# A change to a kernel

A Trainium2 kernel in raw Bass. Each change is traced through the code before it is run; then its result is given, and at the end why.

## The inputs

From the reference program:

~~~python
kernel_name = 'mk_early_fusion_d1_tok_img768_r4_188ae3'
~~~

The reference program's inputs, by name, type and shape:

~~~text
x: float32 [8, 3, 112, 112]
txt: float32 [8, 128, 192]
L0_tok_W: float32 [768, 192]
L0_tok_b: float32 [192]
L0_tok_positions: float32 [1, 192, 14, 14]
L0_tok_cls_embedding: float32 [1, 1, 192]
L0_attn_e: float32 [2, 512, 192]
L0_attn_p: float32 [2, 512, 192]
L0_attn_ln_w: float32 [192]
L0_attn_W_qk: float32 [12, 192]
L0_attn_W_o: float32 [192, 2304]
L0_attn_wte: float32 [50257, 192]
L0_ffn_gate_w: float32 [192, 16]
L0_ffn_gate_b: float32 [16]
L0_ffn_bias: float32 [16]
L0_ffn_Wu: float32 [16, 192, 128]
L0_ffn_bu: float32 [16, 128]
L0_ffn_Wg: float32 [16, 192, 128]
L0_ffn_bg: float32 [16, 128]
L0_ffn_Wd: float32 [16, 128, 192]
L0_ffn_bd: float32 [16, 192]
L0_ffn_sWu: float32 [192, 128]
L0_ffn_sbu: float32 [128]
L0_ffn_sWg: float32 [192, 128]
L0_ffn_sbg: float32 [128]
L0_ffn_sWd: float32 [128, 192]
L0_ffn_sbd: float32 [192]
~~~

## The kernel

This version passes the check below. Parts that the changes do not touch are left out, as marked.

~~~python
from contextlib import ExitStack
import concourse.bass as bass
from concourse import mybir
F32 = mybir.dt.float32
F32R = mybir.dt.float32r
BF16 = mybir.dt.bfloat16
ALU = mybir.AluOpType
ACT = mybir.ActivationFunctionType
AX = mybir.AxisListType
P = 128
EPS = 1e-5
MASKED = -1e30
# ... lines 13 to 24 left out
def early_fusion_kernel(nc, x, txt, tok_W, tok_b, tok_pos, tok_cls, ln_w, W_qk, W_o, wte,
                        gate_w, gate_b, bias, Wu, bu, Wg, bg, Wd, bd, sWu, sbu, sWg, sbg, sWd, sbd, out):
    B, C, HI, WI = x.shape
    NTXT, E = txt.shape[1:]
    PS = 16
    G = HI // PS
    NIMG = 1 + G * G
    S = NIMG + NTXT
    TAIL = S - P
    NH = W_qk.shape[0]
    EB = E - P
    V = wte.shape[0]
    NE = Wu.shape[0]
    HID = Wu.shape[2]
    PAIRS = B // 2
    GRP = 4
    UPB = NH // GRP
    UPP = 2 * UPB
    SP = P + 64
    CW = 2 * S
    TT = 2 * TAIL
    COLS = [(0, P), (CW - P, P), (P, TT)]
    NCH = NH * E // P
    SCALE = float(E) ** -0.5
# ... lines 49 to 54 stand in the diff
    WREST = V - P * WROWS
    assert TAIL <= 64 and EB == 64 and HID == P and WROWS == WR * NCHUNK and NH == GRP * UPB
    assert PAIRS == 4 and PATCH == 48 and G * G <= 64
    NT = 3 * PAIRS
    TG = NE // 2
    TOPK = 4
    ROUTE = 2.5
    NW = NE + 1
    with ExitStack() as ctx:
        def sb(name, shape, dt=F32):
            return ctx.enter_context(nc.sbuf_tensor(name, shape, dt))
        def sem(name):
            return ctx.enter_context(nc.semaphore(name))
        bank = [ctx.enter_context(nc.psum_tensor(f"bank{n}", [P, 512], F32)) for n in range(8)]
        ident = sb("ident", [P, P])
        identb = sb("identb", [P, P], BF16)
        cmask = sb("cmask", [P, P], BF16)
        tmask = sb("tmask", [P, 64], BF16)
        mhalf = sb("mhalf", [P, 4])
# ... lines 74 to 81 left out
        wtok = sb("wtok", [2 * PATCH, HALF, E])
        tokb = sb("tokb", [P, 2])
        posr = sb("posr", [P, 2, 4 * G * G])
        posx = sb("posx", [P, 2, P])
        postab = sb("postab", [P, E])
        area_a = sb("area_a", [P, 2 * NH * SP])
        area_b = sb("area_b", [P, 2 * NH * SP])
        def part_of(area, at, *shape):
            n = 1
            for d in shape[1:]:
                n *= d
            names = "abcd"[:len(shape) - 1]
# ... lines 94 to 100 stand in the diff
        lnw = sb("lnw", [P, E])
        gwa = sb("gwa", [P, NE])
        gwb = sb("gwb", [64, NE])
        gbb = sb("gbb", [P, NE])
        rbias = sb("rbias", [P, NE])
        bdx = sb("bdx", [NW, E])
        hin = sb("hin", [P, B, 2, E])
        htail = sb("htail", [P, PAIRS, E])
        R = sb("R", [P, NT, E])
        z = sb("z", [P, 2, 2, E])
        st = sb("st", [P, 4, 6])
        mv = sb("mv", [P, 4, 2])
        pause = sb("pause", [P, 1])
        ve = sb("ve", [P, 4])
        rs = sb("rs", [P, 4])
        xn = sb("xn", [P, 2, 2, E])
        xa = sb("xa", [P, 2, SP])
        xb = sb("xb", [P, 2, SP])
        qa = part_of(area_a, 0, P, 2, 3, NH, 64)
        qb = part_of(area_b, 0, P, 2, 3, NH, 64)
        nmax = sb("nmax", [P, 2, 6])
        psums = sb("psums", [P, 2, 6])
        rsum = sb("rsum", [P, 6])
        pm = sb("pm", [P, 2, GRP, P])
        pt = sb("pt", [P, 2, 2, S])
        pT0 = sb("pT0", [P, GRP, S])
        pT1 = sb("pT1", [P, GRP, TAIL])
# ... lines 128 to 134 stand in the diff
        cbc = sb("cbc", [P, E])
        fa = part_of(area_a, 0, P, PAIRS, CW)
        fb = part_of(area_a, PAIRS * CW, P, PAIRS, CW)
        xf = hin[:].rearrange("p b c e -> p (b c e)").rearrange("p (i t e) -> p i t e", i=PAIRS, t=3)
        lg = sb("lg", [P, NT, NE])
        mx = sb("mx", [P, NT])
        sc = sb("sc", [P, NT, NE])
        sel = sb("sel", [P, NT, NE])
        gs = sb("gs", [P, NT, TG])
        top8 = sb("top8", [P, NT, 8])
        above = sb("above", [P, NT, NE])
        tied = sb("tied", [P, NT, NE])
# ... lines 147 to 170 left out
        s_const = sem("s_const")
        s_x = [sem(f"s_x{i}") for i in range(PAIRS)]
        s_shift = sem("s_shift")
        s_tokw = sem("s_tokw")
        s_pos = sem("s_pos")
        s_wo = sem("s_wo")
        s_small = sem("s_small")
# ... lines 178 to 180 left out
        s_posx = sem("s_posx")
        s_posps = sem("s_posps")
        s_embps = sem("s_embps")
        s_hin = sem("s_hin")
        s_wops = sem("s_wops")
        s_woT = sem("s_woT")
        s_wqps = sem("s_wqps")
        s_w2 = sem("s_w2")
        s_pad = sem("s_pad")
        var_ready = sem("var_ready")
        rstd_ready = sem("rstd_ready")
# ... lines 192 to 213 left out
        proj_read = sem("proj_read")
        wte_in = [sem("wte_in_even"), sem("wte_in_odd")]
        wbar_ready = sem("wbar_ready")
# ... lines 217 to 239 left out
        wal_ready = sem("wal_ready")
        wbs_ready = sem("wbs_ready")
        up_ready = sem("up_ready")
        gt_ready = sem("gt_ready")
        silu_ready = sem("silu_ready")
        hid_ready = sem("hid_ready")
        down_done = sem("down_done")
        acc_done = sem("acc_done")
        out_done = sem("out_done")
        dve_own = sem("dve_own")
        pool_own = sem("pool_own")
        WLOADS = 6
# ... lines 252 to 263 stand in the diff
            def text_in(n, b0, b1):
                sp.dma_start(hin[NIMG:P, b0:b1, 0, :], txt[b0:b1, 0:TM, :].rearrange("b t e -> t b e")).then_inc(s_text[n], 16)
                sp.dma_start(hin[0:TAIL, b0:b1, 1, :], txt[b0:b1, TM:NTXT, :].rearrange("b t e -> t b e")).then_inc(s_text[n], 16)
            image_in(sp, 0)
            sp.wait_ge(s_zero, 1)
            text_in(0, 0, 2)
            sp.dma_start(hin[NIMG - 1:NIMG, :, 0, :], tok_cls[0].rearrange("a (c e) -> a c e", c=1)
                         .broadcast_to([1, B, E])).then_inc(s_text[0], 16)
            for b in range(2, B, 2):
                image_in(sp, b)
            text_in(1, 2, B)
# ... lines 275 to 286 stand in the diff
            sp.dma_start(rbias[:], bias.rearrange("(a e) -> a e", a=1).broadcast_to([P, NE])).then_inc(s_small2, 16)
            sp.dma_start(bdx[0:NE, :], bd).then_inc(s_small2, 16)
            sp.dma_start(bdx[NE:NW, :], sbd.rearrange("(a e) -> a e", a=1)).then_inc(s_small2, 16)
            def load_in(slot, up, gt):
                for c, w in enumerate((up, gt)):
                    sp.dma_start(wra[:, slot, c, :], w[0:P, :]).then_inc(w_in[slot], 16)
                    sp.dma_start(wrb[0:64, slot, c, :], w[P:E, :]).then_inc(w_in[slot], 16)
                    sp.dma_start(wrb[64:P, slot, c, :], w[P:E, :]).then_inc(w_in[slot], 16)
            def load_down(slot, dn, b1, b2):
                sp.dma_start(wdn[:, slot, :], dn).then_inc(wd_in[slot], 16)
                sp.dma_start(bcol[:, slot, 0:1], b1).then_inc(wd_in[slot], 16)
                sp.dma_start(bcol[:, slot, 1:2], b2).then_inc(wd_in[slot], 16)
# ... lines 299 to 324 left out
            for i in range(PAIRS):
                sp.wait_ge(bias_added, (3 * i + 2) // 2 + 1)
                both, main = slice(2 * i, 2 * i + 2), slice(3 * i, 3 * i + 2)
                sp.dma_start(out[both, 1:NIMG, :].rearrange("b t e -> t b e"), R[0:NIMG - 1, main, :]).then_inc(out_done, 16)
                sp.dma_start(out[both, NIMG:P, :].rearrange("b t e -> t b e"), R[NIMG:P, main, :]).then_inc(out_done, 16)
            sp.wait_ge(out_done, 16 * 5 * PAIRS)
        @block.gpsimd
        def _(pool):
            own = Tally(pool_own)
            wte_v = wte[0:P * WROWS, :].rearrange("(p c r) e -> c p r e", p=P, r=WR)
            own.mark(pool.memset(ident[:], 0.0))
            own.mark(pool.memset(cmask[:], 0.0))
# ... lines 337 to 341 left out
            own.mark(pool.affine_select(out=ident[:], in_=ident[:], compare_op=ALU.not_equal, fill=1.0,
                                        base=0, pattern=[[-1, P]], channel_multiplier=1))
            own.mark(pool.affine_select(out=cmask[:], in_=cmask[:], compare_op=ALU.is_ge, fill=MASKED,
# ... lines 345 to 348 left out
            own.mark(pool.affine_select(out=cmask[:], in_=cmask[:], compare_op=ALU.not_equal, fill=MASKED,
                                        base=-(NIMG - 1), pattern=[[0, P]], channel_multiplier=1))
            pool.wait_ge(pool_own, own.at)
            own.mark(pool.memset(cmask[:, NIMG - 1:NIMG], 0.0))
# ... lines 353 to 360 left out
            own.mark(pool.memset(mhalf[:], -0.5))
# ... lines 362 to 365 left out
            pool.wait_ge(pool_own, own.at)
            own.mark(pool.affine_select(out=shift[:, 0:1], in_=shift[:, 0:1], compare_op=ALU.is_ge, fill=1.0,
                                        base=-(NIMG - 1), pattern=[[0, 1]], channel_multiplier=1))
            own.mark(pool.affine_select(out=shift[:, 1:2], in_=shift[:, 1:2], compare_op=ALU.is_ge, fill=float(TAIL),
                                        base=-TAIL, pattern=[[0, 1]], channel_multiplier=1))
            pool.wait_ge(pool_own, own.at)
            own.mark(pool.affine_select(out=shift[:, 0:1], in_=shift[:, 0:1], compare_op=ALU.not_equal,
                                        fill=-float(NIMG - 1), base=-(NIMG - 1), pattern=[[0, 1]], channel_multiplier=1))
            own.mark(pool.tensor_copy(identb[:], ident[:]))
            own.mark(pool.tensor_copy(nregf[:], nregi[:]))
            pool.wait_ge(pool_own, own.at)
# ... lines 377 to 382 stand in the diff
                    pool.wait_ge(wte_in[side], 16 * (c // 2))
                    pool.dma_start(wacc[:, side], wte_v[c], accum_op=ALU.add,
# ... lines 385 to 407 stand in the diff
            pool.dma_start(wacc[:, 0], wacc[:, 1], accum_op=ALU.add,
                           max_dma_last_dim=4 * WR * E // 2).then_inc(wte_fold, 16)
            def x_lows(i):
                pool.wait_ge(xfT_act, 2 * i + 2)
                pool.tensor_tensor(xal[:, i], fa[:, i], xah[:, i].bitcast(F32), ALU.subtract).then_inc(x_low, 1)
                pool.wait_ge(xfT_dve, 2 * i + 2)
                pool.tensor_tensor(xbl[:, i], fb[:, i], xbh[:, i].bitcast(F32), ALU.subtract).then_inc(x_low, 1)
            for i in range(PAIRS - 1):
                rstd(3, PAIRS + i + 1)
            x_lows(0)
            x_lows(1)
# ... lines 419 to 423 left out
            rstd(3, 2 * PAIRS)
            x_lows(2)
            x_lows(3)
            w_low(1, 1)
            with pool.Fori(0, NE // 2 - 1) as j:
                w_low(0, 2 * j + 2)
                w_low(1, 2 * j + 3)
            w_low(0, NE)
        @block.scalar
        def _(act):
            for g in range(2):
                src = tok_W.rearrange("(q g k) e -> g q k e", g=2, k=HALF)[g]
# ... lines 436 to 445 stand in the diff
                image_in(act, b)
            def turn_out(b, bt):
                act.wait_ge(xnT_psum, bt + 1)
                act.activation(xa[:, b, :], bank[7][:, 0:SP], ACT.Copy).then_inc(xnT_ready, 1)
                act.activation(xb[0:64, b, :], bank[7][0:64, SP:2 * SP], ACT.Copy).then_inc(xnT_ready, 1)
            def exps(u, U):
                sl = u % 2
                act.wait_ge(max_main, U + 1)
                for j in range(GRP):
                    last = act.activation(pm[:, sl, j, :], bank[0][:, j * P:(j + 1) * P], ACT.Exp,
                                          bias=nmax[:, sl, j:j + 1], accum_out=psums[:, sl, j:j + 1])
# ... lines 457 to 462 left out
            def prob_out(u, U):
                act.wait_ge(turned_main, U + 1)
                at = 0 if u < UPB else TAIL
                act.activation(pT0[:, :, at:at + P], bank[2][:, :].rearrange("p (j t) -> p j t", j=GRP),
                               ACT.Copy).then_inc(probT_main, 1)
            def mix_out(u, U):
                g, b = u % UPB, u // UPB
                act.wait_ge(pv_done, 3 * U + 1)
                act.activation(oT[:, 6 * g:6 * g + 2, b * S:(b + 1) * S],
                               bank[4][:, 0:2 * S].rearrange("p (j t) -> p j t", j=2), ACT.Copy).then_inc(ot_act, 1)
            def queries_b(b, bt, groups):
                for g in groups:
                    for h in range(GRP * g, GRP * g + GRP):
                        last = act.activation(qb[0:64, b, :, h, :], xb[0:64, b, :].rearrange("p (c t) -> p c t", c=3),
                                              ACT.Copy, scale=w2b[:, h:h + 1])
                    last.then_inc(qb_ready, 1)
            turn_out(0, 0)
            act.wait_ge(xnT_ready, 2)
            act.wait_ge(s_w2, 2)
            queries_b(0, 0, [0])
            turn_out(1, 1)
# ... lines 484 to 493 stand in the diff
                U = UPP * i
                for u in range(UPP - 1):
                    exps(u + 1, U + u + 1)
                    if u >= 1:
                        mix_out(u - 1, U + u - 1)
                    if u == 3 and not last:
                        turn_out(0, 2 * i + 2)
                    prob_out(u, U + u)
                    if u == 4 and not last:
                        act.wait_ge(xnT_ready, 4 * i + 6)
                        queries_b(0, 2 * i + 2, [0, 1])
# ... lines 505 to 519 left out
            def features_act(i):
                act.wait_ge(xfT_psum, i + 1)
                act.activation(fa[:, i, :], bank[i % 2][:, 0:CW], ACT.Copy).then_inc(xfT_act, 1)
                act.activation(xah[:, i, :], bank[i % 2][:, 0:CW], ACT.Copy).then_inc(xfT_act, 1)
# ... lines 524 to 533 left out
            act.activation(wah[:, 0], wra[:, 0], ACT.Copy).then_inc(wh_ready, 1)
            act.activation(wbt[:], wrb[:, 0], ACT.Copy, scale=sign[:, 0:1]).then_inc(wh_ready, 1)
# ... lines 536 to 541 left out
            def w_high(slot, loads):
                act.wait_ge(w_in[slot], 16 * WLOADS * loads)
                act.activation(wah[:, slot], wra[:, slot], ACT.Copy).then_inc(wh_ready, 1)
                act.activation(wbt[:], wrb[:, slot], ACT.Copy, scale=sign[:, 0:1]).then_inc(wh_ready, 1)
# ... lines 546 to 561 left out
                two_silus(j, False)
            two_silus(NE // 2 - 1, True)
            for q in range(NT // 4):
                act.wait_ge(wT_psum, q + 1)
                act.activation(wT[:, 4 * q:4 * q + 4, :], wT_bank[q][0:NW, :].rearrange("p (t r) -> p t r", t=4),
                               ACT.Copy).then_inc(wT_ready, 1)
            for i in range(PAIRS):
                act.wait_ge(bias_added, (3 * i + 2) // 2 + 1)
                both, main = slice(2 * i, 2 * i + 2), slice(3 * i, 3 * i + 2)
                act.dma_start(out[both, 0:1, :].rearrange("b t e -> t b e"), R[NIMG - 1:NIMG, main, :]).then_inc(out_done, 16)
                for k in range(2):
                    act.dma_start(out[2 * i + k, P:S, :], R[TAIL * k:TAIL * k + TAIL, 3 * i + 2, :]).then_inc(out_done, 16)
# ... lines 574 to 588 stand in the diff
                        last = pe.matmul(emb_bank[i][64 * half:64 * half + G * G, 0:E], tokens, wtok[:, k, :],
# ... lines 590 to 608 stand in the diff
                    pe.wait_ge(xnT_ready, 2 * bt)
                pe.transpose(bank[7][:, 0:P], z[:, b, 0, 0:P], ident[:])
                pe.transpose(bank[7][:, P:SP], z[0:64, b, 1, 0:P], ident[0:64, 0:64])
                pe.transpose(bank[7][0:64, SP:SP + P], z[:, b, 0, P:E], ident[:])
                pe.transpose(bank[7][0:64, SP + P:2 * SP], z[0:64, b, 1, P:E], ident[0:64, 0:64]).then_inc(xnT_psum, 1)
            def scores(u, U):
                g, b = u % UPB, u // UPB
                h = GRP * g
                main = bank[0][:, :].rearrange("p (j t) -> p j t", j=GRP)
                if not isinstance(U, int) or U:
                    pe.wait_ge(exp_main, U)
                split = bank[0][:, :].rearrange("p (j c t) -> p j c t", j=GRP, c=2)
                pe.matmul(split, xa[:, b, 0:P], qa[:, b, 0:2, h:h + GRP, :].rearrange("p c j t -> p j c t"),
                          start=True, stop=False)
                pe.matmul(split, xb[:, b, 0:P], qb[:, b, 0:2, h:h + GRP, :].rearrange("p c j t -> p j c t"),
                          start=False, stop=False)
                pe.matmul(main, identb[:], cmask[:].rearrange("p (a t) -> p a t", a=1).broadcast_to([P, GRP, P]),
# ... lines 626 to 628 left out
                for k in range(2):
                    o = bank[1][:, k * S:(k + 1) * S]
                    pair_a = qa[:, b, 2, h + 2 * k:h + 2 * k + 2, :].rearrange("p j t -> p (j t)")
                    pair_b = qb[:, b, 2, h + 2 * k:h + 2 * k + 2, :].rearrange("p j t -> p (j t)")
# ... lines 633 to 635 left out
                pe.matmul(o, identb[:], tmask[:, 0:TAIL].rearrange("p (a t) -> p a t", a=1).broadcast_to([P, 2, TAIL]),
# ... lines 637 to 640 left out
            def turn_probs(u, U):
                sl = u % 2
                pe.wait_ge(prob_main, U + 1)
                for j in range(GRP):
                    last = pe.transpose(bank[2][:, j * P:(j + 1) * P], pm[:, sl, j, :], ident[:])
                last.then_inc(turned_main, 1)
                pe.wait_ge(prob_tail, U + 1)
                for k in range(2):
                    pe.transpose(bank[3][:, k * P:(k + 1) * P], pt[:, sl, k, 0:P], ident[:])
                    last = pe.transpose(bank[3][0:TAIL, (2 + k) * P:(3 + k) * P], pt[:, sl, k, P:S], ident[:])
                last.then_inc(turned_tail, 1)
            def mix(u, U, i):
# ... lines 653 to 656 left out
                if u == 0:
                    pe.wait_ge(proj_read, 3 * i + 1)
# ... lines 659 to 671 left out
                for jj, o in enumerate(halves):
                    pe.matmul(o, xn[:, b, 0, P:E], pT0[:, jj:GRP:2, :], start=True, stop=True)
                for jj, o in enumerate(halves):
                    last = pe.matmul(o[:, :, tl], xn[:, b, 1, P:E], pT1[:, jj:GRP:2, :], start=False,
                                     stop=True, skip_group_check=True)
                last.then_inc(pv_done, 1)
            def turn_ffn(i):
# ... lines 679 to 682 left out
                for t, (at, n) in enumerate(COLS):
                    pe.transpose(bank[i % 2][:, at:at + n], xf[0:n, i, t, 0:P], ident[0:n, 0:n])
                    last = pe.transpose(bank[2 + i % 2][:, at:at + n], xf[0:n, i, t, P:2 * P], ident[0:n, 0:n])
# ... lines 686 to 696 left out
            def project(U, between=()):
                pe.wait_ge(ot_act, U + UPP)
                pe.wait_ge(ot_dve, 2 * (U + UPB))
                for t, (at, n) in enumerate(COLS):
                    if t == 1:
                        pe.wait_ge(ot_dve, 2 * (U + UPP))
                    o = bank[4][:, t * E:(t + 1) * E] if t < 2 else bank[5][0:TT, 0:E]
                    for c in range(NCH):
                        last = pe.matmul(o, oT[:, c, at:at + n], woT[:, c, :], start=(c == 0), stop=(c == NCH - 1))
                    if t >= 1:
                        last.then_inc(wo_done, 1)
                    for step, k in between[t] if between else ():
                        step(k)
# ... lines 710 to 719 stand in the diff
                pe.wait_ge(wte_rest, 16)
                pe.wait_ge(xnT_ready, 2 * B)
                parts = [wacc[:, 0, r, :] for r in range(4)] + [wrest[:]]
                for o, at, m in ((bank[7][:, 0:1], 0, P), (bank[7][0:64, 1:2], P, 64), (bank[7][64:P, 1:2], P, 64)):
                    for k, part in enumerate(parts):
                        last = pe.matmul(o, part[:, at:at + m], vmean[:], start=(k == 0), stop=(k == len(parts) - 1))
                last.then_inc(avg_psum, 1)
            def mean_projected():
                pe.wait_ge(avg_ready, 1)
                pe.wait_ge(wbar_ready, 1)
                for c in range(3):
                    last = pe.matmul(bank[7][:, E:2 * E], avg[:, c // 2:c // 2 + 1].broadcast_to([P, P]), wbar[:, c, :],
# ... lines 732 to 760 left out
            pe.wait_ge(s_woT, NCH // 2 - 1)
# ... lines 762 to 765 left out
            def products(dst, c, i, k):
                o = dst[:, 0:CW]
# ... lines 768 to 786 left out
            def down(n, st_, k):
                sl = n % 2
                pe.wait_ge(hid_ready, st_ + 1)
                for t, (at, rows) in enumerate(COLS):
# ... lines 791 to 793 left out
                    last = pe.matmul(o, hidT[:, sl, at:at + rows], wdn[:, k, :], start=True, stop=True)
                    if t >= 1:
                        last.then_inc(down_done, 1)
            def expert_steps(n0, st0, j, first, last):
                count = PAIRS if first else 2 * PAIRS
                for m in range(count):
                    n, s_ = n0 + m, st0 + m
                    if not (last and m == count - 1):
# ... lines 802 to 810 left out
                    if last and m == count - 1:
                        pe.wait_ge(wts_ready, 1)
                        pe.wait_ge(hid_ready, s_ + 1)
                        for t in range(NT):
                            turned = pe.transpose(wT_bank[t // 4][0:NW, (t % 4) * P:(t % 4 + 1) * P], wts[:, t, :], ident[:])
# ... lines 816 to 840 left out
                last.then_inc(bias_psum, 1)
        @block.vector
        def _(dve):
            own = Tally(dve_own)
            def link(ins):
                own.mark(ins)
                dve.wait_ge(dve_own, own.at)
            dve.memset(hin[:, :, 1, :], 0.0).then_inc(s_zero, 1)
            own.mark(dve.memset(posx[:], 0.0))
            own.mark(dve.memset(lg[:], 0.0))
            own.mark(dve.memset(scan[:], 0.0))
# ... lines 852 to 858 stand in the diff
                grid = posr[0:rows, part, :].rearrange("p (h a w c) -> p h a w c", h=G, a=2, c=2)[:, :, 0, :, 0]
                for at in (0, 64):
                    last = dve.tensor_scalar(posx[0:rows, part, at:at + G * G].rearrange("p (h w) -> p h w", h=G), grid,
                                             tokb[0:rows, part:part + 1], None, ALU.add)
            last.then_inc(s_posx, 1)
            dve.wait_ge(s_const, 1)
            own.mark(dve.reciprocal(nreg[:], nregf[:]))
            dve.wait_ge(dve_own, own.at)
            own.mark(dve.tensor_scalar(nnreg[:], nreg[:], -1.0, None, ALU.mult))
            dve.wait_ge(s_wqps, 1)
            link(dve.tensor_copy(w2a[:], bank[7][:, 0:NH]))
            link(dve.tensor_copy(w2b[:], bank[7][0:64, NH:2 * NH]))
            dve.scalar_tensor_tensor(out=w2a[:], in0=w2a[:], scalar=SCALE, in1=w2a[:], op0=ALU.mult,
                                     op1=ALU.mult).then_inc(s_w2, 1)
            dve.scalar_tensor_tensor(out=w2b[:], in0=w2b[:], scalar=SCALE, in1=w2b[:], op0=ALU.mult,
                                     op1=ALU.mult).then_inc(s_w2, 1)
            dve.wait_ge(s_w2, 2)
            dve.wait_ge(s_posps, 1)
# ... lines 877 to 886 stand in the diff
                    rows = slice(64 * half, 64 * half + G * G)
                    last = dve.tensor_tensor(hin[0:G * G, 2 * i + half, 0, :], emb_bank[i][rows, 0:E], postab[rows, :], ALU.add)
                last.then_inc(s_hin, 1)
            def stats_begin(tiles, add):
                n = len(tiles)
                for t, src in enumerate(tiles):
                    own.mark(dve.bn_stats(st[0:src.shape[0], t, :], src))
                dve.wait_ge(dve_own, own.at)
                dve.memset(pause[:], 0.0)
                for t, src in enumerate(tiles):
                    own.mark(dve.bn_aggr(mv[0:src.shape[0], t, :], st[0:src.shape[0], t, :]))
                dve.wait_ge(dve_own, own.at)
                dve.tensor_scalar(ve[:, 0:n], mv[:, 0:n, 1], add, None, ALU.add).then_inc(var_ready, 1)
            def norm_begin(h):
                stats_begin([h[:, 0, 0, :], h[:, 0, 1, :], h[:, 1, 0, :], h[:, 1, 1, :]], EPS * EPS / (1.0 + EPS))
            def norm_end(i, h):
                dve.wait_ge(rstd_ready, i + 1)
                for b in range(2):
                    for t in range(2):
                        own.mark(dve.tensor_scalar(z[:, b, t, :], h[:, b, t, :], mv[:, 2 * b + t, 0:1],
                                                   rs[:, 2 * b + t:2 * b + t + 1], ALU.subtract, ALU.mult))
                    dve.wait_ge(dve_own, own.at)
                    dve.tensor_tensor(z[:, b], z[:, b], lnw[:].rearrange("p (a e) -> p a e", a=1)
                                      .broadcast_to([P, 2, E]), ALU.mult).then_inc(z_ready, 1)
# ... lines 911 to 913 left out
            def queries(b, bt, groups=range(UPB)):
                dve.wait_ge(xnT_ready, 2 * bt + 2)
                for h in range(GRP * groups[0], GRP * (groups[-1] + 1)):
                    last = dve.tensor_scalar(qa[:, b, :, h, :], xa[:, b, :].rearrange("p (c t) -> p c t", c=3),
                                             w2a[:, h:h + 1], None, ALU.mult)
                    if h % GRP == GRP - 1:
                        last.then_inc(qa_ready, 1)
            def maxima(u, U):
                sl = u % 2
                dve.wait_ge(scores_main, U + 1)
                dve.tensor_reduce(nmax[:, sl, 0:GRP], bank[0][:, :].rearrange("p (j t) -> p j t", j=GRP), AX.X,
                                  ALU.max, negate=True).then_inc(max_main, 1)
                dve.wait_ge(scores_tail, U + 1)
                dve.tensor_reduce(nmax[:, sl, GRP:GRP + 2], bank[1][:, 0:2 * S].rearrange("p (j t) -> p j t", j=2),
                                  AX.X, ALU.max, negate=True).then_inc(max_tail, 1)
            def divide(u, U):
# ... lines 930 to 932 left out
                link(dve.reciprocal(rsum[:], psums[:, sl, :]))
                dve.tensor_tensor(pm[:, sl], pm[:, sl],
                                  rsum[:, 0:GRP].rearrange("p (j a) -> p j a", a=1).broadcast_to([P, GRP, P]),
                                  ALU.mult).then_inc(prob_main, 1)
                dve.tensor_tensor(pt[:, sl], pt[:, sl],
                                  rsum[:, GRP:GRP + 2].rearrange("p (j a) -> p j a", a=1).broadcast_to([P, 2, S]),
                                  ALU.mult).then_inc(prob_tail, 1)
            def tails_out(u, U):
                at = P if u < UPB else 0
                dve.wait_ge(turned_tail, U + 1)
                dve.tensor_copy(pT0[:, :, at:at + TAIL], bank[3][:, 0:2 * P].rearrange("p (j t) -> p j t", j=GRP)
                                [:, :, 0:TAIL]).then_inc(probT_tail, 1)
                dve.tensor_copy(pT1[0:TAIL, :, :], bank[3][0:TAIL, 2 * P:4 * P].rearrange("p (j t) -> p j t", j=GRP)
# ... lines 946 to 954 left out
            def residual(i):
                for t in range(3):
                    dve.wait_ge(wo_done, 2 * i + (1 if t < 2 else 2))
                    n, m = COLS[t][1], t // 2
                    src = bank[4][:, t * E:(t + 1) * E] if t < 2 else bank[5][0:n, 0:E]
                    old = hin[:, 2 * i + t, 0, :] if t < 2 else htail[0:n, i, :]
                    dve.scalar_tensor_tensor(out=R[0:n, 3 * i + t, :], in0=src, scalar=nreg[0:n, m:m + 1], in1=old,
                                             op0=ALU.mult, op1=ALU.add).then_inc(proj_read, 1)
            def logits(i):
                dve.wait_ge(gate_psum, i + 1)
                dve.tensor_tensor(lg[:, 3 * i:3 * i + 2, :], bank[6][:, 0:2 * NE].rearrange("p (t e) -> p t e", t=2),
                                  gbb[:].rearrange("p (a e) -> p a e", a=1).broadcast_to([P, 2, NE]), ALU.add)
                dve.tensor_tensor(lg[0:TT, 3 * i + 2, :], bank[6][0:TT, 2 * NE:3 * NE], gbb[0:TT, :],
                                  ALU.add).then_inc(gate_ready, 1)
            def tiles_of(i):
                return [R[0:COLS[t][1], 3 * i + t, :] for t in range(3)]
            def correct(i):
                dve.wait_ge(proj_read, 3 * (PAIRS if i == PAIRS - 1 else PAIRS - 1) + 1)
                tiles = tiles_of(i)
                for t in range(3):
                    n, m = COLS[t][1], t // 2
                    own.mark(dve.scalar_tensor_tensor(out=tiles[t], in0=cbc[0:n, :], scalar=nnreg[0:n, m:m + 1],
                                                      in1=tiles[t], op0=ALU.mult, op1=ALU.add))
                dve.wait_ge(dve_own, own.at)
                stats_begin(tiles, EPS)
            def experts_in(i):
                dve.wait_ge(rstd_ready, PAIRS + i + 1)
                tiles = tiles_of(i)
                for t in range(3):
                    n = COLS[t][1]
                    dve.tensor_scalar(xf[0:n, i, t, 0:E], tiles[t], mv[0:n, t, 0:1], rs[0:n, t:t + 1],
                                      ALU.subtract, ALU.mult)
                    last = dve.tensor_scalar(xf[0:n, i, t, E:2 * P], tiles[t][:, P:E], mv[0:n, t, 0:1],
                                             rs[0:n, t:t + 1], ALU.subtract, ALU.mult)
                last.then_inc(xf_ready, 1)
            def w_stack(slot, k):
                dve.wait_ge(wh_ready, 2 * k + 2)
                dve.scalar_tensor_tensor(out=wbs[:, slot], in0=wrb[:, slot], scalar=upper[:, 0:1],
                                         in1=wbt[:].bitcast(F32), op0=ALU.mult, op1=ALU.add).then_inc(wbs_ready, 1)
            def fuse(n, st_):
                sl = n % 2
                dve.wait_ge(gt_ready, st_ + 1)
                dve.wait_ge(silu_ready, st_ + 1)
                if n >= 2:
                    dve.wait_ge(down_done, 2 * (st_ - 1))
                dve.scalar_tensor_tensor(out=hidT[:, sl, 0:CW], in0=bank[2 + sl][:, 0:CW],
                                         scalar=bcol[:, (n // PAIRS) % 2, 1:2], in1=sil[:, sl, :], op0=ALU.add,
                                         op1=ALU.mult).then_inc(hid_ready, 1)
            def features_out(i):
# ... lines 1004 to 1021 stand in the diff
            dve.wait_ge(s_hin, 2)
            norm_begin(hin[:, 2:4])
            maxima(0, 0)
            embeds_out(2)
            embeds_out(3)
            queries(1, 1)
            def pair(i, last, norms):
                U = UPP * i
                for u in range(UPP - 1):
                    divide(u, U + u)
                    maxima(u + 1, U + u + 1)
                    if u >= 1:
# ... lines 1034 to 1042 stand in the diff
                            link(dve.tensor_tensor(rows[:, 0:7, :], rows[:, 0:7, :], rows[:, 7:14, :], ALU.add))
                            dve.tensor_tensor(rows[:, 0:3, :], rows[:, 0:3, :], rows[:, 4:7, :],
                                              ALU.add).then_inc(wsum_ready, 1)
                        if u == 4:
                            dve.wait_ge(avg_psum, 1)
                            dve.tensor_copy(avg[:], bank[7][:, 0:2]).then_inc(avg_ready, 1)
                    if not last:
                        if u == 1:
                            norm_end(i + 1, hin[:, 2 * i + 2:2 * i + 4] if isinstance(i, int) else hin[:, bass.ds(2 * i + 2, 2)])
                        if u == 3:
                            keep(0, i + 1)
                            queries(0, 2 * i + 2, [0])
                        if u == 4:
                            queries(0, 2 * i + 2, [1, 2])
# ... lines 1057 to 1059 left out
                if last:
                    dve.wait_ge(c_psum, 1)
                    link(dve.tensor_copy(cbc[:], bank[7][:, E:2 * E]))
# ... lines 1063 to 1066 left out
                if not last:
                    keep(1, i + 1)
                    queries(1, 2 * i + 3)
# ... lines 1070 to 1100 left out
            def rows(v, n):
                return v.rearrange("p (t a) -> p t a", a=1).broadcast_to([P, NT, n])
            def softmax_start():
                dve.wait_ge(gate_ready, PAIRS)
                link(dve.tensor_reduce(mx[:], lg[:], AX.X, ALU.max))
                dve.tensor_tensor(lg[:], lg[:], rows(mx[:], NE), ALU.subtract).then_inc(nmx_ready, 1)
            def softmax_end():
                dve.wait_ge(gexp, 1)
                link(dve.tensor_reduce(mx[:], sc[:], AX.X, ALU.add))
                link(dve.reciprocal(mx[:], mx[:]))
                link(dve.tensor_tensor(sc[:], sc[:], rows(mx[:], NE), ALU.mult))
                link(dve.tensor_tensor(sel[:], sc[:],
                                       rbias[:].rearrange("p (a e) -> p a e", a=1).broadcast_to([P, NT, NE]), ALU.add))
                link(dve.tensor_reduce(gs[:], sel[:].rearrange("p t (g a) -> p t g a", a=2), AX.X, ALU.add))
            def first_four(v, n):
# ... lines 1116 to 1119 left out
                fourth = top8[:, :, TOPK - 1:TOPK].broadcast_to([P, NT, n])
                own.mark(dve.tensor_tensor(scan[:, 0, :, PAD:PAD + n], v[:, :, 0:n], fourth, ALU.is_equal))
                own.mark(dve.tensor_tensor(c, v[:, :, 0:n], fourth, ALU.is_equal))
                link(dve.tensor_tensor(a, v[:, :, 0:n], fourth, ALU.is_gt))
                own.mark(dve.tensor_reduce(room[:], a, AX.X, ALU.add))
                side, step = 0, 1
                while step < n:
                    link(dve.tensor_tensor(scan[:, 1 - side, :, PAD:PAD + n], scan[:, side, :, PAD:PAD + n],
                                           scan[:, side, :, PAD - step:PAD - step + n], ALU.add))
                    side, step = 1 - side, 2 * step
                own.mark(dve.tensor_tensor(scan[:, side, :, PAD:PAD + n], scan[:, side, :, PAD:PAD + n], rows(room[:], n),
                                           ALU.add))
                dve.wait_ge(dve_own, own.at)
                link(dve.scalar_tensor_tensor(out=c, in0=scan[:, side, :, PAD:PAD + n], scalar=float(TOPK), in1=c,
                                              op0=ALU.is_le, op1=ALU.mult))
                link(dve.tensor_tensor(a, a, c, ALU.add))
            def choose_groups():
                first_four(gs, TG)
                pairs = above[:, :, 0:TG].rearrange("p t (g a) -> p t g a", a=1).broadcast_to([P, NT, TG, 2])
                link(dve.tensor_tensor(sel[:].rearrange("p t (g a) -> p t g a", a=2),
                                       sel[:].rearrange("p t (g a) -> p t g a", a=2), pairs, ALU.mult))
                link(dve.tensor_scalar(gs[:], above[:, :, 0:TG], -1.0, -NEVER, ALU.add, ALU.mult))
                pairs = gs[:].rearrange("p t (g a) -> p t g a", a=1).broadcast_to([P, NT, TG, 2])
                link(dve.tensor_tensor(sel[:].rearrange("p t (g a) -> p t g a", a=2),
                                       sel[:].rearrange("p t (g a) -> p t g a", a=2), pairs, ALU.add))
# ... lines 1145 to 1148 left out
            def gather(n, st_, e):
                sl, i = n % 2, n % PAIRS
                for t in range(3):
# ... lines 1152 to 1154 left out
                    src = bank[4 + sl][:, t * E:(t + 1) * E] if t < 2 else bank[6 + sl][0:TT, 0:E]
                    if t == 0:
                        dve.wait_ge(acc_done, 2 * (st_ - PAIRS + 1)) if n >= PAIRS else None
                    old = R[0:rows_, 3 * i + t, :]
                    last = dve.scalar_tensor_tensor(out=old, in0=src,
                                                    scalar=wts[0:rows_, 3 * i + t, bass.ds(e, 1)], in1=old,
                                                    op0=ALU.mult, op1=ALU.add)
# ... lines 1162 to 1196 left out
            for r in range(NT // 2):
                dve.wait_ge(bias_psum, r + 1)
                dve.tensor_tensor(R[:, 2 * r:2 * r + 2, :], bias_bank[r][:, 0:2 * E].rearrange("p (t e) -> p t e", t=2),
                                  R[:, 2 * r:2 * r + 2, :], ALU.add).then_inc(bias_added, 1)
# ... lines 1201 to 1222 left out
~~~

## The check

Each version is built for the chip and then run in the instruction-level simulator with its race detector on. The run must end, and the outputs must be finite and agree with the reference within bounds. A version can fail by a data race, a semaphore race, a deadlock, NaN or inf, wrong values, a read of memory that it has not written, or a refusal by the build. The simulator fills memory that was never written with NaN and refuses most reads of bytes that still belong to an earlier tile.

## Change 1, to the kernel above

~~~diff
--- before.py
+++ after.py
@@ -49,6 +49,7 @@
     IMG = HI * WI // PS
     HALF = PS // 2
     PATCH = C * PS
+    WARM = 24
     WROWS = V // P
     WR = 14
     NCHUNK = WROWS // WR
@@ -94,7 +95,7 @@
             dims = {c: d for c, d in zip(names, shape[1:])}
             return area[0:shape[0], at:at + n].rearrange(f"p ({' '.join(names)}) -> p {' '.join(names)}", **dims)
         woT = sb("woT", [P, NCH, E])
-        wo_low = sb("wo_low", [64, NCH, P])
+        wo_low = sb("wo_low", [P, NCH // 2, P])
         wqk = sb("wqk", [NH, E])
         w2a = sb("w2a", [P, NH])
         w2b = sb("w2b", [64, NH])
@@ -128,7 +129,7 @@
         oT = sb("oT", [P, NCH, CW])
         xflat = oT[0:2 * PATCH].rearrange("p c t -> p (c t)")[:, 0:B * IMG]
         ximg = xflat.rearrange("p (b s) -> p b s", b=B)
-        wo_raw = [R[:].rearrange("p t e -> p (t e)").rearrange("p (c k) -> p c k", c=NCH), wo_low]
+        wo_high = R[:].rearrange("p t e -> p (t e)").rearrange("p (c k) -> p c k", c=NCH)
         wbar = sb("wbar", [P, 3, E])
         wrest = sb("wrest", [P, E])
         avg = sb("avg", [P, 2])
@@ -252,12 +253,14 @@
         DLOADS = 3
         block = ctx.enter_context(nc.Block())
         def image_in(queue, b):
+            def rows_in(at, c, left):
+                dst = ximg[at:at + PS, b].rearrange("p (g w) -> p g w", g=G)
+                src = x[b, c].rearrange("(g p) w -> p g w", p=PS)
+                queue.dma_start(dst[:, :, 0:WI - left], src[:, :, left:WI]).then_inc(s_x[b // 2], 16)
             for c in range(C):
-                at = (0, PS, 4 * PS)[c]
-                queue.dma_start(ximg[at:at + PS, b].rearrange("p (g w) -> p g w", g=G),
-                                x[b, c].rearrange("(g p) w -> p g w", p=PS)).then_inc(s_x[b // 2], 16)
-            queue.dma_start(ximg[5 * PS:6 * PS, b].rearrange("p (g w) -> p g w", g=G)[:, :, 0:WI - HALF],
-                            x[b, C - 1].rearrange("(g p) w -> p g w", p=PS)[:, :, HALF:WI]).then_inc(s_x[b // 2], 16)
+                rows_in((0, PS, 4 * PS)[c], c, 0)
+            for c in range(2 if b < 2 else 0, C):
+                rows_in((2 * PS, 3 * PS, 5 * PS)[c], c, HALF)
         @block.sync
         def _(sp):
             TM = P - NIMG
@@ -275,12 +278,15 @@
             tails = txt[:, TM:NTXT, :].rearrange("(i k) t e -> k t i e", k=2)
             for k in range(2):
                 sp.dma_start(htail[TAIL * k:TAIL * k + TAIL, :, :], tails[k]).then_inc(s_text[1], 16)
-            for part, rows in ((0, P), (1, 64)):
-                src = W_o[P * part:P * part + rows, :].rearrange("o (q j e) -> o q j e", q=NH // 2, j=2)
-                dst = wo_raw[part][0:rows].rearrange("o (q c) e -> o q c e", c=3)
+            def heads_in(dst, src, q):
+                dst = dst.rearrange("o (q c) e -> o q c e", c=3)
+                src = src.rearrange("o (q j e) -> o q j e", q=q, j=2)
                 for j in range(2):
                     sp.dma_start(dst[:, :, j, :], src[:, :, j, 0:P]).then_inc(s_wo, 16)
                     sp.dma_start(dst[:, :, 2, 64 * j:64 * j + 64], src[:, :, j, P:E]).then_inc(s_wo, 16)
+            heads_in(wo_high, W_o[0:P, :], NH // 2)
+            for half in range(2):
+                heads_in(wo_low[64 * half:64 * half + 64], W_o[P:E, NH * E // 2 * half:NH * E // 2 * (half + 1)], NH // 4)
             sp.dma_start(gwa[:], gate_w[0:P, :]).then_inc(s_small2, 16)
             sp.dma_start(gwb[:], gate_w[P:E, :]).then_inc(s_small2, 16)
             sp.dma_start(gbb[:], gate_b.rearrange("(a e) -> a e", a=1).broadcast_to([P, NE])).then_inc(s_small2, 16)
@@ -377,6 +383,12 @@
             own.mark(pool.tensor_tensor(nregf[:], nregf[:], shift[:], ALU.add))
             pool.wait_ge(pool_own, own.at)
             pool.memset(wts[:], 1.0).then_inc(s_const, 1)
+            pool.wait_ge(s_const, 1)
+            pool.memset(qb[64:P], 0.0).then_inc(s_pad, 1)
+            pool.wait_ge(s_pad, 3)
+            def rstd(n, count):
+                pool.wait_ge(var_ready, count)
+                pool.tensor_tensor(rs[:, 0:n], ve[:, 0:n], mhalf[:, 0:n], ALU.pow).then_inc(rstd_ready, 1)
             def add_rows(c):
                 side = c % 2
                 if c >= 2:
@@ -385,23 +397,19 @@
                                    max_dma_last_dim=4 * WR * E // 2).then_inc(wte_in[side], 16)
                 else:
                     pool.dma_start(wacc[:, side], wte_v[c]).then_inc(wte_in[side], 16)
-            pool.wait_ge(s_x[0], 128)
-            pool.wait_ge(s_tokw, 64)
+            rstd(4, 1)
+            pool.wait_ge(s_wo, 16 * 12)
             pool.dma_start(wrest[0:WREST, :], wte[P * WROWS:V, :]).then_inc(wte_rest, 16)
-            def rstd(n, count):
-                pool.wait_ge(var_ready, count)
-                pool.tensor_tensor(rs[:, 0:n], ve[:, 0:n], mhalf[:, 0:n], ALU.pow).then_inc(rstd_ready, 1)
             add_rows(0)
             add_rows(1)
-            rstd(4, 1)
             rstd(4, 2)
-            for c in range(2, 10):
+            for c in range(2, 8):
                 add_rows(c)
             rstd(4, 3)
-            for c in range(10, 18):
+            for c in range(8, 16):
                 add_rows(c)
             rstd(4, 4)
-            for c in range(18, NCHUNK):
+            for c in range(16, NCHUNK):
                 add_rows(c)
             for side in range(2):
                 pool.wait_ge(wte_in[side], 8 * NCHUNK)
@@ -436,10 +444,10 @@
                 act.dma_start(wtok[2 * PS * g:2 * PS * g + 2 * PS], src[0:2 * PS]).then_inc(s_tokw, 16)
                 act.dma_start(wtok[4 * PS + PS * g:5 * PS + PS * g], src[2 * PS:PATCH]).then_inc(s_tokw, 16)
             image_in(act, 1)
+            act.dma_start(tokb[:, 0:1], tok_b[0:P].rearrange("(e a) -> e a", a=1)).then_inc(s_pos, 16)
+            act.dma_start(tokb[0:64, 1:2], tok_b[P:E].rearrange("(e a) -> e a", a=1)).then_inc(s_pos, 16)
             act.dma_start(posr[:, 0, :], tok_pos[0, 0:P].rearrange("d h w -> d (h w)")).then_inc(s_pos, 16)
             act.dma_start(posr[0:64, 1, :], tok_pos[0, P:E].rearrange("d h w -> d (h w)")).then_inc(s_pos, 16)
-            act.dma_start(tokb[:, 0:1], tok_b[0:P].rearrange("(e a) -> e a", a=1)).then_inc(s_pos, 16)
-            act.dma_start(tokb[0:64, 1:2], tok_b[P:E].rearrange("(e a) -> e a", a=1)).then_inc(s_pos, 16)
             act.dma_start(wqk[:], W_qk).then_inc(s_small, 16)
             act.dma_start(lnw[:], ln_w.rearrange("(a e) -> a e", a=1).broadcast_to([P, E])).then_inc(s_small, 16)
             for b in range(3, B, 2):
@@ -484,10 +492,10 @@
             queries_b(0, 0, [1])
             exps(0, 0)
             queries_b(0, 0, [2])
-            for c in range(0, NCH, 2):
-                act.wait_ge(s_wops, c // 2 + 1)
-                act.activation(woT[:, c:c + 2, :], bank[4 + (c // 2) % 2][:, 0:2 * E].rearrange("p (c e) -> p c e", c=2),
-                               ACT.Copy).then_inc(s_woT if c + 2 < NCH else proj_read, 1)
+            for c in range(NCH // 2):
+                act.wait_ge(s_wops, c + 1)
+                act.activation(woT[:, c::NCH // 2, :], bank[4 + c % 2][:, 0:2 * E].rearrange("p (c e) -> p c e", c=2),
+                               ACT.Copy).then_inc(s_woT if c + 1 < NCH // 2 else proj_read, 1)
             act.wait_ge(xnT_ready, 4)
             queries_b(1, 1, range(UPB))
             def pair(i, last):
@@ -574,15 +582,13 @@
         @block.tensor
         def _(pe):
             pe.wait_ge(s_const, 1)
-            pe.wait_ge(s_small, 32)
-            pe.transpose(bank[7][:, 0:NH], wqk[:, 0:P], ident[0:NH, 0:NH])
-            pe.transpose(bank[7][0:64, NH:2 * NH], wqk[:, P:E], ident[0:NH, 0:NH]).then_inc(s_wqps, 1)
-            pe.wait_ge(s_posx, 1)
-            pe.transpose(bank[4][:, 0:P], posx[:, 0, :], ident[:])
-            pe.transpose(bank[4][:, P:E], posx[0:64, 1, :], ident[0:64, 0:64]).then_inc(s_posps, 1)
+            for _ in range(WARM):
+                pe.matmul(bank[0][:, :], identb[:], cmask[:].rearrange("p (a t) -> p a t", a=1).broadcast_to([P, GRP, P]),
+                          start=True, stop=True)
             def embed(i):
-                pe.wait_ge(s_x[i], 128)
-                pe.wait_ge(s_shift, i + 1)
+                pe.wait_ge(s_x[i], 16 * (8 if i == 0 else 12))
+                if i == 0:
+                    pe.wait_ge(s_shift, 1)
                 for k in range(HALF):
                     for half in range(2):
                         tokens = ximg[:, 2 * i + half, k:k + PS * (G * G - 1) + 1:PS]
@@ -590,19 +596,25 @@
                                          start=(k == 0), stop=(k == HALF - 1))
                 last.then_inc(s_embps, 1)
             def output_weights():
-                pe.wait_ge(s_wo, 16 * 8)
+                pe.wait_ge(s_wo, 16 * 12)
                 pe.wait_ge(s_hin, 2)
-                for c in range(NCH):
-                    if c >= 4 and c % 2 == 0:
-                        pe.wait_ge(s_woT, c // 2 - 1)
-                    for part, rows in ((0, P), (1, 64)):
-                        last = pe.transpose(bank[4 + (c // 2) % 2][:, (c % 2) * E + part * P:(c % 2) * E + part * P + rows],
-                                            wo_raw[part][0:rows, c, :], ident[0:rows, 0:rows])
-                    if c % 2:
-                        last.then_inc(s_wops, 1)
+                for c in range(NCH // 2):
+                    if c >= 2:
+                        pe.wait_ge(s_woT, c - 1)
+                    o = bank[4 + c % 2][:, 0:2 * E].rearrange("p (c e) -> p c e", c=2)
+                    for k in range(2):
+                        pe.transpose(o[:, k, 0:P], wo_high[:, c + NCH // 2 * k, :], ident[:])
+                    pe.transpose(o[:, :, P:E], wo_low[:, c, :], ident[:]).then_inc(s_wops, 1)
             pe.wait_ge(s_tokw, 64)
             embed(0)
+            pe.wait_ge(s_small, 32)
+            pe.transpose(bank[7][:, 0:NH], wqk[:, 0:P], ident[0:NH, 0:NH])
+            pe.transpose(bank[7][0:64, NH:2 * NH], wqk[:, P:E], ident[0:NH, 0:NH]).then_inc(s_wqps, 1)
+            pe.wait_ge(s_posx, 1)
+            pe.transpose(bank[4][:, 0:P], posx[:, 0, :], ident[:])
+            pe.transpose(bank[4][:, P:E], posx[0:64, 1, :], ident[0:64, 0:64]).then_inc(s_posps, 1)
             embed(1)
+            embed(2)
             def turn_in(b, bt, i):
                 pe.wait_ge(z_ready, 2 * i + b + 1)
                 if not isinstance(bt, int) or bt:
@@ -710,10 +722,9 @@
             turn_in(0, 0, 0)
             turn_in(1, 1, 0)
             pe.wait_ge(s_pad, 3)
+            embed(3)
             queries_in(0, 0)
             scores(0, 0)
-            embed(2)
-            embed(3)
             output_weights()
             def mean():
                 pe.wait_ge(wsum_ready, 1)
@@ -852,7 +863,9 @@
             own.mark(dve.memset(mv[:], 1.0))
             dve.memset(xb[64:P], 0.0).then_inc(s_pad, 1)
             dve.memset(pT1[:], 0.0).then_inc(s_pad, 1)
-            dve.memset(qb[64:P], 0.0).then_inc(s_pad, 1)
+            dve.wait_ge(s_x[0], 128)
+            at = 2 * IMG - HALF
+            dve.tensor_copy(xflat[2 * PS:4 * PS, 0:at], xflat[0:2 * PS, HALF:HALF + at]).then_inc(s_shift, 1)
             dve.wait_ge(dve_own, own.at)
             dve.wait_ge(s_pos, 64)
             for part, rows in ((0, P), (1, 64)):
@@ -877,10 +890,6 @@
             link(dve.tensor_copy(postab[:], bank[4][:, 0:E]))
             dve.wait_ge(s_small, 32)
             link(dve.tensor_scalar(lnw[:], lnw[:], (1.0 + EPS) ** -0.5, None, ALU.mult))
-            def shift_in(i):
-                dve.wait_ge(s_x[i], 128)
-                at, n = 2 * i * IMG, 2 * IMG - HALF
-                dve.tensor_copy(xflat[2 * PS:4 * PS, at:at + n], xflat[0:2 * PS, at + HALF:at + HALF + n]).then_inc(s_shift, 1)
             def embeds_out(i):
                 dve.wait_ge(s_embps, i + 1)
                 for half in range(2):
@@ -1004,18 +1013,13 @@
                 dve.wait_ge(xfT_psum, i + 1)
                 dve.tensor_copy(fb[:, i, :], bank[2 + i % 2][:, 0:CW]).then_inc(xfT_dve, 1)
                 dve.tensor_copy(xbh[:, i, :], bank[2 + i % 2][:, 0:CW]).then_inc(xfT_dve, 1)
-            shift_in(0)
-            shift_in(1)
             embeds_out(0)
             dve.wait_ge(s_text[0], 48)
             dve.wait_ge(s_hin, 1)
             norm_begin(hin[:, 0:2])
             embeds_out(1)
             norm_end(0, hin[:, 0:2])
-            queries(0, 0, [0])
-            shift_in(2)
-            shift_in(3)
-            queries(0, 0, [1, 2])
+            queries(0, 0)
             keep(0, 0)
             keep(1, 0)
             dve.wait_ge(s_text[1], 64)
@@ -1034,9 +1038,15 @@
                         mix_out(u - 1, U + u - 1)
                     tails_out(u, U + u)
                     if last:
-                        if u == 1:
-                            dve.tensor_reduce(wbar[:], woT[:].rearrange("p (q c) o -> p c o q", c=3), AX.X,
-                                              ALU.add).then_inc(wbar_ready, 1)
+                        if u < 3:
+                            link(dve.tensor_tensor(wbar[:], woT[:, 0:3, :] if u == 0 else wbar[:],
+                                                   woT[:, 3 * u + 3:3 * u + 6, :], ALU.add))
+                        else:
+                            done = dve.tensor_tensor(wbar[:], wbar[:], woT[:, 3 * u + 3:3 * u + 6, :], ALU.add)
+                            if u == 3:
+                                link(done)
+                            else:
+                                done.then_inc(wbar_ready, 1)
                         if u == 3:
                             rows = wacc[:, 0]
                             dve.wait_ge(wte_fold, 16)
~~~

### Trace

1. The diff, hunk by hunk.
- WARM = 24 is added.
- `wo_low` changes from [64, 18, 128] to [128, 9, 128]. `wo_raw` is replaced by `wo_high`, a view of `R`.
- `image_in` issues 4 DMAs for b < 2 and 6 for the rest, all incrementing `s_x`.
- `heads_in` issues 12 DMAs on `s_wo`.
- Pool takes over the `qb[64:P]` memset (`s_pad`) and waits on `s_pad` and `s_wo`. `rstd(4,1)` moves earlier, and the wte ranges are regrouped.
- Act reorders `tokb`/`posr`. `woT` is copied as chunks c and c+9 from banks 4/5.
- PE gets warm matmuls into bank 0, new waits in `embed`, `output_weights` rewritten, and the wqk/posx transposes and the embeds reordered.
- DVE drops the qb memset, does one shift for pair 0, issues `queries(0, 0)` whole, and sums `wbar` in five steps.

2. Constants: E = 192, B = 8, NH ≤ 128 and divisible by 4. `R` as (c k) gives 12*192 = 2304 = NCH*128, so NCH = 18, NH = 12, UPB = 3, UPP = 6. `wo_low` falls from 9216 to 4608 bytes per partition, so space shrinks.

3. Image DMAs. For b = 0 the plain rows go to partitions 0, 16, 64, and `range(2, 3)` sends c = 2 to 80. Four DMAs for each of two images give 128, which matches `16 * 8`. For b = 2 the shifted rows go to 32, 48, 80, so six DMAs times two images give 192 = `16 * 12`. Partitions 32:64 receive channels 0 and 1, as the removed DVE copy gave. Are unwritten bytes read? The last 8 columns of each WI row stay unwritten. `tokens` reads columns 16m + k with k ≤ 7, so within a row at most 16(G-1)+7 = WI-9, which is below WI-8. No unwritten byte is read.

4. Pair 0 shift. The copy writes partitions 32:64, columns 0 to 2*IMG-9, from columns 8 to 2*IMG-1, after `dve.wait_ge(s_x[0], 128)`. PE waits for `s_shift` 1 only at i = 0. Columns of later images belong to DMAs, so nothing overlaps. The view aliases `oT`. Its first writer, `mix_out`, waits for `pv_done`, which PE increments after all embeds, so reuse is ordered.

5. `s_wo`: high gives 4, each half gives 4, total 12. Both waiters use `16 * 12`. For the low half, W_o columns 1152*half onward hold six heads. `q = NH // 4` = 3, and `dst` (q c) has 9 chunks. Local chunk c of half k is global chunk c + 9k. The transpose of `wo_low[:, c, :]` yields columns (half, o), 128 wide. `o[:, :, P:E]` is [P, 2, 64], so k = half lands at chunk c + 9k. `wo_high[:, c + 9k, :]` agrees, and ACT writes `woT[:, c::9, :]`, which has two entries for every c from 0 to 8.

6. Output weight handshake. At c = 2 PE waits for `s_woT` 1, the copy of c = 0 in bank 4. At c = 8 it waits for 7, the copy of c = 6. ACT increments `s_woT` for c = 0 to 7, total 8 = `NCH // 2 - 1`, and c = 8 increments `proj_read`. `mix` at u = 0 waits for `proj_read` 3*i+1, so bank 4 is free before reuse. Bank 4 held postab input; PE waits for `s_hin` 2, which DVE issues after the linked postab copy.

7. Are the new operand forms legal? The warm matmul writes a 2-D [P, 512] output from a [P, 4, 128] moving operand, and one transpose writes a [P, 2, 64] output from [128, 128]. Element counts match (512 and 128), 512 fp32 fill one bank, and each output keeps to one bank. The Trainium skill puts no equal-rank rule on such operands. A builder check on shape is not visible, so a small doubt stays.

8. Warm matmuls read `identb` and `cmask`. Both are finished before `pool.memset(wts[:], 1.0).then_inc(s_const, 1)`, since Pool waits on its own tally first, and PE waits for `s_const`. Results are finite, and the `start=True` of `scores` overwrites bank 0. The writer of bank 0 is PE both times, in program order.

9. `s_pad`: two DVE increments and one Pool increment make 3. PE and Pool both wait for 3. ACT writes only `qb[0:64]`, disjoint. Later reuse of the area follows PE work gated by `s_pad`, so the moved memset remains ordered.

10. Pool order. Does `rstd(4, 1)` close a cycle? It needs `var_ready` 1, hence `norm_begin`, `s_hin` 1, `s_embps` 1, `s_x[0]`, `s_shift` 1, `s_tokw` and `s_const`. `s_const` is already issued and the SP/ACT loads do not wait for Pool work after it. `s_wo` needs only SP DMAs and, ahead of them, `sp.wait_ge(s_zero, 1)`, which DVE's first memset meets. No cycle forms. The chunk ranges 2–8, 8–16 and 16–NCHUNK cover the chunks once each. The former split 10–18 with a final wait of `8 * NCHUNK` implies NCHUNK ≥ 18, so nothing is overcounted.

11. Early PE and DVE order. DVE issues the shift, then posx, then waits for `s_wqps`. PE runs `embed(0)` first, then wqk and posx transposes, each of whose producers precede. `turn_in` overwrites bank 7 only after `z_ready` 1, later than DVE's w2a/w2b copies.

12. Does the early `embed(2)` hit a bank still being read? It now has no wait for DVE beyond `s_x[2]`. Formerly `turn_in` stood before it, whose `z_ready` came after `embeds_out(0)` and `embeds_out(1)`. If `emb_bank[2]` were the same as `emb_bank[0]` or `emb_bank[1]`, this would be a race. The definition of `emb_bank` is left out. Four indexed entries, with no reuse wait in `embed`, point to distinct banks. For entries 2 and 3, banks 4 and 5 were excluded by `output_weights`. No printed line shows a clash. `embed(3)` comes after both `turn_in` calls, so it keeps its former order after the first two reads.

13. DVE's `queries(0, 0)` runs heads 0–11 and increments `qa_ready` three times, as the split calls did. `maxima(0, 0)` needs `scores`, which now follows `embed(3)`; that waits only for `s_x[3]`. No cycle.

14. `wbar`: u = 0 adds chunks 0:3 and 3:6, u = 1 adds 6:9, u = 2 adds 9:12, u = 3 adds 12:15, u = 4 adds 15:18. Chunk 3q+c over q = 0–5 is complete. Each step through u = 3 is linked, so the read-after-write is waited for. The increment at u = 4 precedes the `avg_ready` copy in the same trip, and `mean_projected` already waits for `avg_ready`, so no new block arises. Reading `woT` at u = 0 of the last pair follows earlier `wo_done` waits, whose projections used all of `woT`.

15. Weighing: counts, layouts and orders close. The riskiest new access is the early `embed(2)` write. Its own line carries only the `s_x[2]` wait, and it closes by the four-entry `emb_bank[i]` indexing rather than by a semaphore. The 3-D transpose output is the second doubt. The forecast is a pass.

Verdict before the run: it passes the check (chance of passing: 77 in 100).

### Result

The version passed the check.

## Why change 1 passed

A near version failed with a data race:

~~~text
RaceCondition: Serialization hazard (Pool instruction with Q7 core 0 writing SBUF partitions 64-79 then Pool instruction with Q7 core 4 writing SBUF partitions 64-79): the earlier instruction is Pool instruction #32 and engine Pool is only synchronized with Pool instructions through #31 when the current instruction issues; two Q7 cores both reading, or both writing, the same 16 SBUF partitions at the same time can corrupt data and hang the Pool engine (seen on trn2 hardware). Make the Pool engine wait for the earlier instruction's completion before it issues the current one.
Earlier instruction:
[cut]
~~~

From that version to this one:

~~~diff
--- before.py
+++ after.py
@@ -386,4 +386,5 @@
             pool.wait_ge(s_const, 1)
             pool.memset(qb[64:P], 0.0).then_inc(s_pad, 1)
+            pool.wait_ge(s_pad, 3)
             def rstd(n, count):
                 pool.wait_ge(var_ready, count)
~~~

One line carries the risk. `pool.memset(qb[64:P], 0.0).then_inc(s_pad, 1)` starts at partition 64, so Q7 core 0 writes partitions 64-79. The next Pool compute instruction is the `pool.tensor_tensor(rs[:, 0:n], ...)` of `rstd(4, 1)`. It starts at partition 0, so core 4 writes 64-79. The buffers differ, but the partitions are the same.

`pool.wait_ge(s_pad, 3)` separates them. The printed increments of `s_pad` are two on DVE (`xb[64:P]`, `pT1`) and Pool's own, so 3 cannot be reached until Pool's memset has completed.

Without that line the near version stopped with the race: core 0 then core 4 on 64-79, with #32 not waited for. That pair is likely the memset and the first `rstd`. `var_ready` does not help, because no printed wait on the DVE path to it covers `s_pad`. "Synchronized ... through #31" fits `pool.wait_ge(s_const, 1)`, which covers the `wts` memset and protects the opposite change of start, 0 to 64.

The rule that two cores must not both write the same 16 partitions unordered comes from the message. The Trainium skill adds that consecutive Pool instructions are no barrier between cores.

On a chip. No chip run of this version is shown, and a pass in the simulator leaves that open.

The trace in hindsight. The outcome was right, but the trace missed the deciding risk. Step 9 counted "Two DVE increments and one Pool increment make 3" correctly and noted that Pool waits for 3, yet did not look at Pool's next compute instruction. Step 10 tested the Pool order for a cycle and not for overlap of Q7 cores. Step 15 named `embed(2)` as riskiest.

One wording is false: step 12, "no wait for DVE beyond `s_x[2]`". `s_x[2]` is incremented by DMAs, and the DVE waits before it on PE are `s_shift` 1 and `s_posx` 1.

Step 12 rests on the left-out `emb_bank` definition. The end of step 9, on later reuse of the area, and step 14's `wo_done` remark also lean on lines left out. The pass settles, for this check, step 7's operand doubt and step 12's bank doubt.

To carry over. When a Pool compute instruction with a start partition other than 0 is put next to one starting at 0, and both read, or both write, some of the same 16 partitions on different Q7 cores, check that a wait or an explicit drain holds Pool until the first one's completion, even if the buffers differ, and that an awaited count cannot be met without that completion.
